# A change to a kernel

A Trainium2 kernel in raw Bass. Each change is traced through the code before it is run; then its result is given, and at the end why.

## The inputs

From the reference program:

~~~python
kernel_name = 'mk_dlrm_tower_d1_rec_r8_0976c5'
~~~

The reference program's inputs, by name, type and shape:

~~~text
dense_ctx: float32 [512, 16]
ids: int32 [512, 27]
tbl_0: float32 [125000, 128]
tbl_1: float32 [1250, 128]
tbl_2: float32 [12500, 128]
tbl_3: float32 [1000, 128]
tbl_4: float32 [1250, 128]
tbl_5: float32 [1250, 128]
tbl_6: float32 [1000, 128]
tbl_7: float32 [1000, 128]
tbl_8: float32 [1000, 128]
tbl_9: float32 [1250, 128]
tbl_10: float32 [1250, 128]
tbl_11: float32 [12500, 128]
tbl_12: float32 [1000, 128]
tbl_13: float32 [1000, 128]
tbl_14: float32 [1250, 128]
tbl_15: float32 [1250, 128]
tbl_16: float32 [12500, 128]
tbl_17: float32 [1000, 128]
tbl_18: float32 [1000, 128]
tbl_19: float32 [12500, 128]
tbl_20: float32 [1250, 128]
tbl_21: float32 [1000, 128]
tbl_22: float32 [1250, 128]
tbl_23: float32 [1250, 128]
tbl_24: float32 [1000, 128]
tbl_25: float32 [1250, 128]
tbl_26: float32 [1000, 128]
W_top1: float32 [367, 512]
b_top1: float32 [512]
W_top2: float32 [512, 256]
b_top2: float32 [256]
W_top3: float32 [256, 1]
~~~

## The kernel

This version passes the check below.

~~~python
import concourse.bass as bass
from concourse import mybir
from contextlib import ExitStack
TABLES = 27
DIM = 128
BATCH = 512
DENSE = 16
H1 = 512
H2 = 256
PAIRS = TABLES * (TABLES - 1) // 2
CHUNKS = 8
ONEHOT = [3, 6, 7, 8, 12, 13, 17, 18, 21, 24]
GATHER = [f for f in range(TABLES) if f not in ONEHOT]
SLOTS = GATHER + ONEHOT
def pair_rows():
    order = []
    for k in range(1, (TABLES - 1) // 2 + 1):
        for i in range(TABLES):
            a, b = sorted((SLOTS[i], SLOTS[(i + k) % TABLES]))
            order.append(b * (b - 1) // 2 + a)
    return order
def dlrm_tower(nc, dense_ctx, ids, onehot_ids, smalls, tables, W1, b1, W2, b2, W3, out):
    fp32 = mybir.dt.float32
    fp32r = mybir.dt.float32r
    i32 = mybir.dt.int32
    ALU = mybir.AluOpType
    ACT = mybir.ActivationFunctionType
    P = 128
    TILES = BATCH // P
    SLOT = 32
    J = P // SLOT
    GRAMS = P // J
    GROUP = 4
    NGATHER, NONE = len(GATHER), len(ONEHOT)
    GROUPS = [list(range(f, min(f + GROUP, NGATHER))) for f in range(0, NGATHER, GROUP)]
    RING = 3
    HOTS = 3
    BY_DVE = 7
    BY_ACT = CHUNKS - BY_DVE
    ROW_TILES = 2
    NG = len(GROUPS)
    PER_BANK = GRAMS // 2
    REACH = (TABLES - 1) // 2
    KC = (PAIRS + DENSE + 1 + P - 1) // P
    KLAST = PAIRS + DENSE + 1 - (KC - 1) * P
    PER_U = GRAMS // (H1 // P)
    U1, U2 = H1 // P, H2 // P
    ctx = ExitStack()
    with ctx:
        def sb(name, shape, dt=fp32):
            return ctx.enter_context(nc.sbuf_tensor(name, shape, dt))
        def ps(name, shape):
            return ctx.enter_context(nc.psum_tensor(name, shape, fp32))
        def sem(name):
            return ctx.enter_context(nc.semaphore(name))
        idx = sb("idx", [P, TILES, TABLES], i32)
        rows = sb("rows", [P, ROW_TILES, NGATHER, DIM])
        spread = sb("spread", [P, RING, BATCH], i32)
        rowI = sb("rowI", [P, CHUNKS], i32)
        row_no = sb("row_no", [P, CHUNKS])
        row_neg = sb("row_neg", [P, CHUNKS])
        small = sb("small", [P, RING, CHUNKS, DIM])
        high = sb("high", [P, 2, CHUNKS, DIM], fp32r)
        low = sb("low", [P, 2, CHUNKS, DIM], fp32r)
        hot_dve = sb("hot_dve", [P, HOTS, BY_DVE, BATCH], fp32r)
        hot_act = sb("hot_act", [P, HOTS, BY_ACT, BATCH], fp32r)
        away = sb("away", [P, BY_ACT, BATCH])
        cols = sb("cols", [P, BATCH, SLOT])
        ident = sb("ident", [P, P])
        ones = sb("ones", [P, P])
        turned = sb("turned", [P, TABLES + REACH, SLOT])
        feat = sb("feat", [P, TILES, KC * P])
        featT = sb("featT", [P, KC, P])
        w1 = sb("w1", [P, KC, H1])
        w2 = sb("w2", [P, U1, H2])
        w3 = sb("w3", [P, U2])
        b2c = sb("b2c", [P, U2])
        h1 = sb("h1", [P, U1, P])
        h2 = sb("h2", [P, U2, P])
        y = sb("y", [1, BATCH])
        psT = [ps(f"psT{i}", [P, GROUP, P]) for i in range(2)]
        psG = [ps(f"psG{i}", [P, 2, 512]) for i in range(2)]
        psA = ps("psA", [P, 512])
        psH = ps("psH", [P, U1, P])
        LAST = TILES - 1
        def gram_ps(t, g):
            o = g % PER_BANK * TABLES
            return psG[t % 2][:, g // PER_BANK, o:o + TABLES]
        psZ = psH[:, 0:KC, :]
        psH2 = psA[:, 0:H2].rearrange("p (c b) -> p c b", c=U2)
        psY = psA[0:1, H2:H2 + P]
        def ps_lookup(i):
            return psG[1][:, i % 2, :]
        ids_in = sem("ids_in")
        dense_in = sem("dense_in")
        w1_in = sem("w1_in")
        w2_in = sem("w2_in")
        spread_in = [sem(f"spread_in{i}") for i in range(RING)]
        small_in = [sem(f"small_in{i}") for i in range(RING)]
        row_ids = sem("row_ids")
        row_nos = sem("row_nos")
        high_made = sem("high_made")
        low_made = sem("low_made")
        hot_made_dve = sem("hot_made_dve")
        hot_made_act = sem("hot_made_act")
        away_made = sem("away_made")
        looked_up = sem("looked_up")
        lookup_kept = sem("lookup_kept")
        gathered = [sem(f"gathered{g}") for g in range(NG)]
        ones_set = sem("ones_set")
        ident_set = sem("ident_set")
        pads_set = sem("pads_set")
        group_turned = sem("group_turned")
        group_kept_dve = sem("group_kept_dve")
        group_kept_act = sem("group_kept_act")
        gram_done = sem("gram_done")
        blocks_turned = sem("blocks_turned")
        pairs_packed = sem("pairs_packed")
        feat_turned = sem("feat_turned")
        feat_kept = sem("feat_kept")
        h1_done = sem("h1_done")
        h1_kept = sem("h1_kept")
        h2_done = sem("h2_done")
        h2_kept = sem("h2_kept")
        y_done = sem("y_done")
        y_kept = sem("y_kept")
        y_out = sem("y_out")
        block = ctx.enter_context(nc.Block())
        def hot(i, c):
            return hot_dve[:, i % HOTS, c, :] if c < BY_DVE else hot_act[:, i % HOTS, c - BY_DVE, :]
        WARM = 17
        AFTER = [[], [0], [1], [2], [], [3], [], [4], [], [5]]
        EARLY = 1
        def by_dve(t, g):
            q = t * NG + g
            return q >= NG + EARLY and (t, g) in ((1, 3), (2, 2), (2, 4), (3, 1), (3, 3))
        def moved(dve, t, g):
            return sum(by_dve(q // NG, q % NG) == dve for q in range(t * NG + g))
        @block.sync
        def _(sp):
            sp.dma_start(idx[:, :, :], ids.rearrange("(t p) f -> p t f", p=P)).then_inc(ids_in, 16)
            def load_small(i):
                sp.dma_start(spread[:, i % RING, :], onehot_ids[i:i + 1, :].partition_broadcast(P)
                             ).then_inc(spread_in[i % RING], 16)
                sp.dma_start(small[:, i % RING, :, :], smalls[:, i, :, :]
                             ).then_inc(small_in[i % RING], 16)
            for i in range(RING):
                load_small(i)
            sp.dma_start(feat[:, :, PAIRS:PAIRS + DENSE],
                         dense_ctx.rearrange("(t p) f -> p t f", p=P)).then_inc(dense_in, 16)
            sp.dma_start(w1[:, 0:KC - 1, :],
                         W1[0:(KC - 1) * P, :].rearrange("(c p) n -> p c n", p=P)).then_inc(w1_in, 16)
            sp.dma_start(w1[0:KLAST - 1, KC - 1, :], W1[(KC - 1) * P:PAIRS + DENSE, :]).then_inc(w1_in, 16)
            sp.dma_start(w1[KLAST - 1:KLAST, KC - 1, :], b1).then_inc(w1_in, 16)
            sp.dma_start(w2[:, :, :], W2.rearrange("(c p) n -> p c n", p=P)).then_inc(w2_in, 16)
            sp.dma_start(w3[:, :], W3).then_inc(w2_in, 16)
            sp.dma_start(b2c[:, :], b2).then_inc(w2_in, 16)
            for i in range(RING, NONE):
                sp.wait_ge(low_made, i - RING + 1)
                sp.wait_ge(hot_made_dve, (i - RING + 1) * BY_DVE)
                sp.wait_ge(hot_made_act, (i - RING + 1) * BY_ACT)
                load_small(i)
            sp.wait_ge(y_kept, TILES)
            sp.dma_start(out, y[0:1, :]).then_inc(y_out, 16)
            sp.wait_ge(y_out, 16)
        @block.gpsimd
        def _(pool):
            nc.gpsimd.memset(ones[:, :], 1.0).then_inc(ones_set, 1)
            pool.wait_ge(ones_set, 1)
            nc.gpsimd.affine_select(out=ident[:, :], in_=ones[:, :], compare_op=ALU.is_equal, fill=0.0,
                                    base=0, pattern=[[-1, P]], channel_multiplier=1).then_inc(ident_set, 1)
            nc.gpsimd.iota(rowI[:, :], pattern=[[1, CHUNKS]], base=0, channel_multiplier=CHUNKS
                           ).then_inc(row_ids, 1)
            pool.wait_ge(ids_in, 16)
            for t in range(TILES):
                for g, group in enumerate(GROUPS):
                    if t > 0:
                        pool.wait_ge(gathered[g], 16 * len(group) * t)
                    if t >= ROW_TILES:
                        pool.wait_ge(group_turned, (t - ROW_TILES) * NG + g + 1)
                    for s in group:
                        f = GATHER[s]
                        pool.indirect_dma_start(rows[:, t % ROW_TILES, s, :], None, tables[f],
                                                bass.IndirectOffsetOnAxis(ap=idx[:, t, f:f + 1], axis=0)
                                                ).then_inc(gathered[g], 16)
        @block.tensor
        def _(pe):
            def turn_group(t, g):
                group = GROUPS[g]
                pe.wait_ge(gathered[g], 16 * len(group) * (t + 1))
                last = max((q for q in range(t * NG + g) if q % NG % 2 == g % 2), default=-1)
                if last >= 0 and by_dve(last // NG, last % NG):
                    pe.wait_ge(group_kept_dve, moved(True, 0, last + 1))
                elif last >= 0:
                    pe.wait_ge(group_kept_act, moved(False, 0, last + 1))
                for i, f in enumerate(group):
                    last = nc.tensor.transpose(psT[g % 2][:, i, :], rows[:, t % ROW_TILES, f, :], ident[:, :])
                last.then_inc(group_turned, 1)
            def lookup(i):
                if i >= 2:
                    pe.wait_ge(lookup_kept, i - 1)
                pe.wait_ge(high_made, i + 1)
                for c in range(CHUNKS):
                    if c < BY_DVE:
                        pe.wait_ge(hot_made_dve, i * BY_DVE + c + 1)
                    else:
                        pe.wait_ge(hot_made_act, i * BY_ACT + c - BY_DVE + 1)
                    nc.tensor.matmul(ps_lookup(i), high[:, i % 2, c, :], hot(i, c), start=(c == 0), stop=False)
                pe.wait_ge(low_made, i + 1)
                for c in range(CHUNKS):
                    last = nc.tensor.matmul(ps_lookup(i), low[:, i % 2, c, :], hot(i, c), start=False,
                                            stop=(c == CHUNKS - 1))
                last.then_inc(looked_up, 1)
            def layer1(t, units):
                if units[0] == 0:
                    pe.wait_ge(feat_kept, t + 1)
                for u in units:
                    for c in range(KC):
                        k = P if c < KC - 1 else KLAST
                        last = nc.tensor.matmul(psH[:, u, :], w1[0:k, c, u * P:(u + 1) * P], featT[0:k, c, :],
                                                start=(c == 0), stop=(c == KC - 1))
                if units[-1] == U1 - 1:
                    last.then_inc(h1_done, 1)
            def gram_products(t):
                if t == 0:
                    pe.wait_ge(lookup_kept, NONE)
                if moved(True, t + 1, 0) > 0:
                    pe.wait_ge(group_kept_dve, moved(True, t + 1, 0))
                pe.wait_ge(group_kept_act, moved(False, t + 1, 0))
                if t >= 2:
                    pe.wait_ge(blocks_turned, t - 1)
                for g in range(GRAMS):
                    if 0 < t < LAST and g % PER_U == PER_U - 1:
                        layer1(t - 1, [g // PER_U])
                    for j in range(J):
                        b = t * P + g * J + j
                        last = nc.tensor.matmul(gram_ps(t, g)[j * SLOT:(j + 1) * SLOT, :],
                                                cols[:, b, 0:SLOT], cols[:, b, 0:TABLES], start=True, stop=True)
                last.then_inc(gram_done, 1)
            def turn_feat(t):
                pe.wait_ge(pairs_packed, t + 1)
                if t > 0:
                    pe.wait_ge(h1_kept, t)
                for c in range(KC):
                    last = nc.tensor.transpose(psZ[:, c, :], feat[:, t, c * P:(c + 1) * P], ident[:, :])
                last.then_inc(feat_turned, 1)
            def layer2(t):
                pe.wait_ge(h1_kept, t + 1)
                if t > 0:
                    pe.wait_ge(y_kept, t)
                for u in range(U2):
                    for c in range(U1):
                        last = nc.tensor.matmul(psH2[:, u, :], w2[:, c, u * P:(u + 1) * P], h1[:, c, :],
                                                start=(c == 0), stop=(c == U1 - 1))
                last.then_inc(h2_done, 1)
            def layer3(t):
                pe.wait_ge(h2_kept, t + 1)
                for c in range(U2):
                    last = nc.tensor.matmul(psY, w3[:, c:c + 1], h2[:, c, :], start=(c == 0), stop=(c == U2 - 1))
                last.then_inc(y_done, 1)
            pe.wait_ge(ident_set, 1)
            for _ in range(WARM):
                nc.tensor.matmul(ps_lookup(1)[:, 0:P], ident[:, :], ones[:, :], start=True, stop=True)
            for i in range(NONE):
                lookup(i)
                for q in AFTER[i]:
                    turn_group(q // NG, q % NG)
            pe.wait_ge(pads_set, 1)
            pe.wait_ge(dense_in, 16)
            pe.wait_ge(w1_in, 48)
            pe.wait_ge(w2_in, 48)
            gram_products(0)
            for g in range(EARLY, NG):
                turn_group(1, g)
            turn_feat(0)
            gram_products(1)
            turn_group(2, 0)
            turn_group(2, 1)
            layer2(0)
            for g in range(2, NG):
                turn_group(2, g)
            turn_feat(1)
            gram_products(2)
            layer3(0)
            turn_group(3, 0)
            turn_group(3, 1)
            turn_feat(2)
            layer2(1)
            turn_group(3, 2)
            layer1(2, range(U1))
            layer3(1)
            for g in range(3, NG):
                turn_group(3, g)
            gram_products(3)
            layer2(2)
            layer3(2)
            turn_feat(3)
            layer1(3, range(U1))
            layer2(3)
            layer3(3)
        def group_cols(t, g):
            group = GROUPS[g]
            return cols[:, t * P:(t + 1) * P, group[0]:group[0] + len(group)]
        def group_ps(g):
            return psT[g % 2][:, 0:len(GROUPS[g]), :].rearrange("p f b -> p b f")
        def blocks(t, m):
            return psG[t % 2][:, :, 0:PER_BANK * TABLES].rearrange(
                "p a (g m) -> p m a g", g=PER_BANK)[:, 0:m, :, :]
        @block.vector
        def _(dve):
            nc.vector.memset(cols[:, :, TABLES:SLOT], 0.0)
            nc.vector.memset(feat[:, :, PAIRS + DENSE:PAIRS + DENSE + 1], 1.0)
            nc.vector.memset(feat[:, :, PAIRS + DENSE + 1:KC * P], 0.0).then_inc(pads_set, 1)
            def keep_group(t, g):
                dve.wait_ge(group_turned, t * NG + g + 1)
                nc.vector.tensor_copy(group_cols(t, g), group_ps(g)).then_inc(group_kept_dve, 1)
            def keep_groups(t, groups):
                for g in groups:
                    if by_dve(t, g):
                        keep_group(t, g)
            def turn_blocks(t):
                dve.wait_ge(gram_done, t + 1)
                if t > 0:
                    dve.wait_ge(pairs_packed, t)
                nc.vector.transpose(turned[:, 0:TABLES, :].rearrange("p m n -> p (m n)"), blocks(t, TABLES))
                nc.vector.transpose(turned[:, TABLES:TABLES + REACH, :].rearrange("p m n -> p (m n)"),
                                    blocks(t, REACH)).then_inc(blocks_turned, 1)
            def keep_feat(t):
                dve.wait_ge(feat_turned, t + 1)
                if t > 0:
                    dve.wait_ge(h1_done, t)
                nc.vector.tensor_copy(featT[:, :, :], psZ).then_inc(feat_kept, 1)
            def keep_y(t):
                dve.wait_ge(y_done, t + 1)
                nc.vector.tensor_copy(y[0:1, t * P:(t + 1) * P], psY).then_inc(y_kept, 1)
            def split_low(i):
                dve.wait_ge(high_made, i + 1)
                if i >= 2:
                    dve.wait_ge(looked_up, i - 1)
                nc.vector.tensor_tensor(low[:, i % 2, :, :], small[:, i % RING, :, :],
                                        high[:, i % 2, :, :].bitcast(fp32), ALU.subtract
                                        ).then_inc(low_made, 1)
            def make_hot(i):
                dve.wait_ge(spread_in[i % RING], 16 * (i // RING + 1))
                if i >= HOTS:
                    dve.wait_ge(looked_up, i - HOTS + 1)
                for c in range(BY_DVE):
                    nc.vector.tensor_scalar(hot_dve[:, i % HOTS, c, :], spread[:, i % RING, :], row_no[:, c:c + 1],
                                            None, ALU.is_equal).then_inc(hot_made_dve, 1)
            dve.wait_ge(row_ids, 1)
            nc.vector.tensor_copy(row_no[:, :], rowI[:, :])
            nc.vector.tensor_scalar(row_neg[:, :], rowI[:, :], -1.0, None, ALU.mult).then_inc(row_nos, 1)
            dve.wait_ge(row_nos, 1)
            make_hot(0)
            split_low(0)
            for i in range(NONE):
                if i + 1 < NONE:
                    make_hot(i + 1)
                    split_low(i + 1)
                for q in AFTER[i]:
                    if by_dve(q // NG, q % NG):
                        keep_group(q // NG, q % NG)
            turn_blocks(0)
            keep_groups(1, range(EARLY, NG))
            keep_feat(0)
            turn_blocks(1)
            keep_groups(2, range(NG))
            keep_feat(1)
            turn_blocks(2)
            keep_y(0)
            keep_groups(3, (0, 1))
            keep_feat(2)
            keep_groups(3, (2,))
            keep_y(1)
            keep_groups(3, range(3, NG))
            turn_blocks(3)
            keep_y(2)
            keep_feat(3)
            keep_y(3)
        @block.scalar
        def _(act):
            def keep_group(t, g):
                act.wait_ge(group_turned, t * NG + g + 1)
                nc.scalar.copy(group_cols(t, g), group_ps(g)).then_inc(group_kept_act, 1)
            def keep_round(t, r):
                if r == 0 and t >= 2:
                    act.wait_ge(blocks_turned, t - 1)
                n = ROUNDS * t + r
                act.wait_ge(gram_done, n + 1)
                for j in (0, 1):
                    last = nc.scalar.copy(gram_dst(t, r, j), gram_block(n, j))
                last.then_inc(gram_kept_act, 1)
            def keep_groups(t, groups):
                for g in groups:
                    if not by_dve(t, g):
                        keep_group(t, g)
            def pack_pairs(t):
                act.wait_ge(blocks_turned, t + 1)
                ring = turned[:, :, :].rearrange("p m n -> p (m n)")
                src = bass.AP(ring.tensor, ring.offset + SLOT, [ring.ap[0], [SLOT, REACH], [SLOT + 1, TABLES]])
                nc.scalar.copy(feat[:, t, 0:PAIRS].rearrange("p (k i) -> p k i", k=REACH), src
                               ).then_inc(pairs_packed, 1)
            def keep_h1(t):
                act.wait_ge(h1_done, t + 1)
                if t > 0:
                    act.wait_ge(h2_done, t)
                nc.scalar.activation(h1[:, :, :], psH[:, :, :], ACT.Relu).then_inc(h1_kept, 1)
            def keep_h2(t):
                act.wait_ge(h2_done, t + 1)
                if t > 0:
                    act.wait_ge(y_done, t)
                for u in range(U2):
                    last = nc.scalar.activation(h2[:, u, :], psH2[:, u, :], ACT.Relu, bias=b2c[:, u:u + 1])
                last.then_inc(h2_kept, 1)
            def split_high(i):
                act.wait_ge(small_in[i % RING], 16 * (i // RING + 1))
                if i >= 2:
                    act.wait_ge(looked_up, i - 1)
                nc.scalar.copy(high[:, i % 2, :, :], small[:, i % RING, :, :]).then_inc(high_made, 1)
            def make_hot(i):
                act.wait_ge(spread_in[i % RING], 16 * (i // RING + 1))
                if i > 0:
                    act.wait_ge(hot_made_act, i * BY_ACT)
                for c in range(BY_ACT):
                    nc.scalar.activation(away[:, c, :], spread[:, i % RING, :], ACT.Abs,
                                         bias=row_neg[:, BY_DVE + c:BY_DVE + c + 1]).then_inc(away_made, 1)
                if i >= HOTS:
                    act.wait_ge(looked_up, i - HOTS + 1)
                for c in range(BY_ACT):
                    act.wait_ge(away_made, i * BY_ACT + c + 1)
                    nc.scalar.activation(hot_act[:, i % HOTS, c, :], away[:, c, :], ACT.Relu, bias=1.0, scale=-1.0
                                         ).then_inc(hot_made_act, 1)
            def keep_lookup(i):
                act.wait_ge(looked_up, i + 1)
                nc.scalar.copy(cols[:, :, NGATHER + i], ps_lookup(i)).then_inc(lookup_kept, 1)
            act.wait_ge(ones_set, 1)
            nc.scalar.activation(h1[0:1, 0, :], ones[0:1, :], ACT.Abs)
            act.wait_ge(row_nos, 1)
            make_hot(0)
            split_high(0)
            for i in range(NONE):
                if i + 1 < NONE:
                    make_hot(i + 1)
                    split_high(i + 1)
                keep_lookup(i)
                for q in AFTER[i]:
                    if not by_dve(q // NG, q % NG):
                        keep_group(q // NG, q % NG)
            keep_groups(1, range(EARLY, 3))
            pack_pairs(0)
            keep_groups(1, range(3, NG))
            pack_pairs(1)
            keep_h1(0)
            keep_groups(2, (0, 1))
            act.wait_ge(w2_in, 48)
            keep_h2(0)
            keep_groups(2, range(2, NG))
            pack_pairs(2)
            keep_h1(1)
            keep_groups(3, (0, 1))
            keep_h2(1)
            keep_groups(3, (2,))
            keep_h1(2)
            keep_groups(3, range(3, NG))
            pack_pairs(3)
            keep_h2(2)
            keep_h1(3)
            keep_h2(3)
def kernel(**inputs):
    import numpy as np
    import concourse.bacc as bacc
    from concourse.bass_utils import run_bass_kernel_spmd
    nc = bacc.Bacc("TRN2", target_bir_lowering=False, num_devices=1)
    arrays = {}
    def given(name, a):
        arrays[name] = np.ascontiguousarray(a)
        return nc.dram_tensor(name, arrays[name].shape, mybir.dt.from_np(arrays[name].dtype),
                              kind="ExternalInput").ap()
    w = np.asarray(inputs["W_top1"])
    w = np.concatenate([w[np.array(pair_rows())], w[PAIRS:]], axis=0)
    ids = np.asarray(inputs["ids"]).reshape(-1, 4, 32, TABLES).transpose(0, 2, 1, 3).reshape(BATCH, TABLES)
    smalls = np.zeros((len(ONEHOT), 128 * CHUNKS, DIM), np.float32)
    for i, f in enumerate(ONEHOT):
        smalls[i, :len(inputs[f"tbl_{f}"])] = inputs[f"tbl_{f}"]
    smalls = smalls.reshape(len(ONEHOT), 128, CHUNKS, DIM).transpose(1, 0, 2, 3)
    args = [given("dense_dram", inputs["dense_ctx"]), given("ids_dram", ids),
            given("onehot_ids_dram", ids[:, ONEHOT].T),
            given("smalls_dram", smalls),
            [given(f"table{f}_dram", inputs[f"tbl_{f}"]) if f in GATHER else None for f in range(TABLES)],
            given("w1_dram", w), given("b1_dram", np.asarray(inputs["b_top1"]).reshape(1, H1)),
            given("w2_dram", inputs["W_top2"]),
            given("b2_dram", np.asarray(inputs["b_top2"]).reshape(H2 // 128, 128).T),
            given("w3_dram", np.asarray(inputs["W_top3"]).reshape(H2 // 128, 128).T)]
    out = nc.dram_tensor("y_dram", (1, BATCH), mybir.dt.float32, kind="ExternalOutput").ap()
    dlrm_tower(nc, *args, out)
    r = run_bass_kernel_spmd(nc, [arrays], core_ids=[0])
    return r.results[0]["y_dram"].reshape(BATCH, 1)
~~~

## The check

Each version is built for the chip and then run in the instruction-level simulator with its race detector on. The run must end, and the outputs must be finite and agree with the reference within bounds. A version can fail by a data race, a semaphore race, a deadlock, NaN or inf, wrong values, a read of memory that it has not written, or a refusal by the build. The simulator fills memory that was never written with NaN and refuses most reads of bytes that still belong to an earlier tile.

## Change 1, to the kernel above

~~~diff
--- before.py
+++ after.py
@@ -86,8 +86,12 @@
         def gram_ps(t, g):
             o = g % PER_BANK * TABLES
             return psG[t % 2][:, g // PER_BANK, o:o + TABLES]
-        psZ = psH[:, 0:KC, :]
-        psH2 = psA[:, 0:H2].rearrange("p (c b) -> p c b", c=U2)
+        def feat_ps(t, c):
+            return psH[:, c, :] if t < LAST or c == 0 else psG[LAST % 2][:, c - 1, 0:P]
+        def h1_ps(t, u):
+            return psH[:, u, :] if t < LAST else psT[u][:, 0, :] if u < 2 else psG[1 - LAST % 2][:, u - 2, 0:P]
+        def h2_ps(t, u):
+            return psA[:, u * P:(u + 1) * P] if t < LAST or u == 0 else psH[:, 1, :]
         psY = psA[0:1, H2:H2 + P]
         def ps_lookup(i):
             return psG[1][:, i % 2, :]
@@ -129,11 +133,11 @@
         def hot(i, c):
             return hot_dve[:, i % HOTS, c, :] if c < BY_DVE else hot_act[:, i % HOTS, c - BY_DVE, :]
         WARM = 17
-        AFTER = [[], [0], [1], [2], [], [3], [], [4], [], [5]]
-        EARLY = 1
+        AFTER = [[], [0], [1], [2], [], [3], [], [4], [], [5, 6]]
+        EARLY = 2
         def by_dve(t, g):
             q = t * NG + g
-            return q >= NG + EARLY and (t, g) in ((1, 3), (2, 2), (2, 4), (3, 1), (3, 3))
+            return q >= NG + EARLY and (t, g) in ((1, 4), (2, 2), (2, 4), (3, 1), (3, 3))
         def moved(dve, t, g):
             return sum(by_dve(q // NG, q % NG) == dve for q in range(t * NG + g))
         @block.sync
@@ -211,16 +215,37 @@
                     last = nc.tensor.matmul(ps_lookup(i), low[:, i % 2, c, :], hot(i, c), start=False,
                                             stop=(c == CHUNKS - 1))
                 last.then_inc(looked_up, 1)
+            def turn_feat(t):
+                pe.wait_ge(pairs_packed, t + 1)
+                if t > 0:
+                    pe.wait_ge(h1_kept, U1 * t)
+                for c in range(KC):
+                    nc.tensor.transpose(feat_ps(t, c), feat[:, t, c * P:(c + 1) * P], ident[:, :]
+                                        ).then_inc(feat_turned, 1)
             def layer1(t, units):
-                if units[0] == 0:
-                    pe.wait_ge(feat_kept, t + 1)
                 for u in units:
                     for c in range(KC):
+                        if u == 0:
+                            pe.wait_ge(feat_kept, KC * (t + 1) if t < LAST else KC * t + c + 1)
                         k = P if c < KC - 1 else KLAST
-                        last = nc.tensor.matmul(psH[:, u, :], w1[0:k, c, u * P:(u + 1) * P], featT[0:k, c, :],
+                        last = nc.tensor.matmul(h1_ps(t, u), w1[0:k, c, u * P:(u + 1) * P], featT[0:k, c, :],
                                                 start=(c == 0), stop=(c == KC - 1))
-                if units[-1] == U1 - 1:
                     last.then_inc(h1_done, 1)
+            def layer2(t, units):
+                if t > 0:
+                    pe.wait_ge(y_kept, t)
+                for u in units:
+                    for c in range(U1):
+                        if u == 0:
+                            pe.wait_ge(h1_kept, U1 * t + c + 1)
+                        last = nc.tensor.matmul(h2_ps(t, u), w2[:, c, u * P:(u + 1) * P], h1[:, c, :],
+                                                start=(c == 0), stop=(c == U1 - 1))
+                    last.then_inc(h2_done, 1)
+            def layer3(t):
+                for c in range(U2):
+                    pe.wait_ge(h2_kept, U2 * t + (c + 1 if t == LAST else U2))
+                    last = nc.tensor.matmul(psY, w3[:, c:c + 1], h2[:, c, :], start=(c == 0), stop=(c == U2 - 1))
+                last.then_inc(y_done, 1)
             def gram_products(t):
                 if t == 0:
                     pe.wait_ge(lookup_kept, NONE)
@@ -230,34 +255,17 @@
                 if t >= 2:
                     pe.wait_ge(blocks_turned, t - 1)
                 for g in range(GRAMS):
-                    if 0 < t < LAST and g % PER_U == PER_U - 1:
-                        layer1(t - 1, [g // PER_U])
+                    if 0 < t < LAST and g == PER_U // 2:
+                        turn_feat(t - 1)
+                        if t > 1:
+                            layer3(t - 2)
+                    if 0 < t < LAST and g >= PER_U and (g - PER_U) % (PER_U - 2) == 2:
+                        layer1(t - 1, [(g - PER_U) // (PER_U - 2)])
                     for j in range(J):
                         b = t * P + g * J + j
                         last = nc.tensor.matmul(gram_ps(t, g)[j * SLOT:(j + 1) * SLOT, :],
                                                 cols[:, b, 0:SLOT], cols[:, b, 0:TABLES], start=True, stop=True)
                 last.then_inc(gram_done, 1)
-            def turn_feat(t):
-                pe.wait_ge(pairs_packed, t + 1)
-                if t > 0:
-                    pe.wait_ge(h1_kept, t)
-                for c in range(KC):
-                    last = nc.tensor.transpose(psZ[:, c, :], feat[:, t, c * P:(c + 1) * P], ident[:, :])
-                last.then_inc(feat_turned, 1)
-            def layer2(t):
-                pe.wait_ge(h1_kept, t + 1)
-                if t > 0:
-                    pe.wait_ge(y_kept, t)
-                for u in range(U2):
-                    for c in range(U1):
-                        last = nc.tensor.matmul(psH2[:, u, :], w2[:, c, u * P:(u + 1) * P], h1[:, c, :],
-                                                start=(c == 0), stop=(c == U1 - 1))
-                last.then_inc(h2_done, 1)
-            def layer3(t):
-                pe.wait_ge(h2_kept, t + 1)
-                for c in range(U2):
-                    last = nc.tensor.matmul(psY, w3[:, c:c + 1], h2[:, c, :], start=(c == 0), stop=(c == U2 - 1))
-                last.then_inc(y_done, 1)
             pe.wait_ge(ident_set, 1)
             for _ in range(WARM):
                 nc.tensor.matmul(ps_lookup(1)[:, 0:P], ident[:, :], ones[:, :], start=True, stop=True)
@@ -272,31 +280,33 @@
             gram_products(0)
             for g in range(EARLY, NG):
                 turn_group(1, g)
-            turn_feat(0)
             gram_products(1)
             turn_group(2, 0)
             turn_group(2, 1)
-            layer2(0)
-            for g in range(2, NG):
+            layer2(0, (0,))
+            turn_group(2, 2)
+            turn_group(2, 3)
+            for g in range(4, NG):
                 turn_group(2, g)
-            turn_feat(1)
+            layer2(0, (1,))
             gram_products(2)
-            layer3(0)
             turn_group(3, 0)
             turn_group(3, 1)
+            layer2(1, range(U2))
+            turn_group(3, 2)
             turn_feat(2)
-            layer2(1)
-            turn_group(3, 2)
-            layer1(2, range(U1))
+            turn_group(3, 3)
             layer3(1)
-            for g in range(3, NG):
+            layer1(2, (0, 1))
+            for g in range(4, NG):
                 turn_group(3, g)
+            layer1(2, (2, 3))
             gram_products(3)
-            layer2(2)
+            layer2(2, range(U2))
+            turn_feat(3)
             layer3(2)
-            turn_feat(3)
             layer1(3, range(U1))
-            layer2(3)
+            layer2(3, range(U2))
             layer3(3)
         def group_cols(t, g):
             group = GROUPS[g]
@@ -326,10 +336,15 @@
                 nc.vector.transpose(turned[:, TABLES:TABLES + REACH, :].rearrange("p m n -> p (m n)"),
                                     blocks(t, REACH)).then_inc(blocks_turned, 1)
             def keep_feat(t):
-                dve.wait_ge(feat_turned, t + 1)
                 if t > 0:
-                    dve.wait_ge(h1_done, t)
-                nc.vector.tensor_copy(featT[:, :, :], psZ).then_inc(feat_kept, 1)
+                    dve.wait_ge(h1_done, U1 * t)
+                if t < LAST:
+                    dve.wait_ge(feat_turned, KC * (t + 1))
+                    nc.vector.tensor_copy(featT[:, :, :], psH[:, 0:KC, :]).then_inc(feat_kept, KC)
+                else:
+                    for c in range(KC):
+                        dve.wait_ge(feat_turned, KC * t + c + 1)
+                        nc.vector.tensor_copy(featT[:, c, :], feat_ps(t, c)).then_inc(feat_kept, 1)
             def keep_y(t):
                 dve.wait_ge(y_done, t + 1)
                 nc.vector.tensor_copy(y[0:1, t * P:(t + 1) * P], psY).then_inc(y_kept, 1)
@@ -366,16 +381,17 @@
             turn_blocks(1)
             keep_groups(2, range(NG))
             keep_feat(1)
+            keep_y(0)
             turn_blocks(2)
-            keep_y(0)
             keep_groups(3, (0, 1))
+            keep_groups(3, (2,))
             keep_feat(2)
-            keep_groups(3, (2,))
+            keep_groups(3, (3,))
             keep_y(1)
-            keep_groups(3, range(3, NG))
+            keep_groups(3, range(4, NG))
             turn_blocks(3)
+            keep_feat(3)
             keep_y(2)
-            keep_feat(3)
             keep_y(3)
         @block.scalar
         def _(act):
@@ -401,17 +417,22 @@
                 nc.scalar.copy(feat[:, t, 0:PAIRS].rearrange("p (k i) -> p k i", k=REACH), src
                                ).then_inc(pairs_packed, 1)
             def keep_h1(t):
-                act.wait_ge(h1_done, t + 1)
                 if t > 0:
-                    act.wait_ge(h2_done, t)
-                nc.scalar.activation(h1[:, :, :], psH[:, :, :], ACT.Relu).then_inc(h1_kept, 1)
+                    act.wait_ge(h2_done, U2 * t)
+                if t < LAST:
+                    act.wait_ge(h1_done, U1 * (t + 1))
+                    nc.scalar.activation(h1[:, :, :], psH[:, :, :], ACT.Relu).then_inc(h1_kept, U1)
+                else:
+                    for u in range(U1):
+                        act.wait_ge(h1_done, U1 * t + u + 1)
+                        nc.scalar.activation(h1[:, u, :], h1_ps(t, u), ACT.Relu).then_inc(h1_kept, 1)
             def keep_h2(t):
-                act.wait_ge(h2_done, t + 1)
                 if t > 0:
                     act.wait_ge(y_done, t)
                 for u in range(U2):
-                    last = nc.scalar.activation(h2[:, u, :], psH2[:, u, :], ACT.Relu, bias=b2c[:, u:u + 1])
-                last.then_inc(h2_kept, 1)
+                    act.wait_ge(h2_done, U2 * t + (u + 1 if t == LAST else U2))
+                    nc.scalar.activation(h2[:, u, :], h2_ps(t, u), ACT.Relu, bias=b2c[:, u:u + 1]
+                                         ).then_inc(h2_kept, 1)
             def split_high(i):
                 act.wait_ge(small_in[i % RING], 16 * (i // RING + 1))
                 if i >= 2:
@@ -446,22 +467,20 @@
                 for q in AFTER[i]:
                     if not by_dve(q // NG, q % NG):
                         keep_group(q // NG, q % NG)
-            keep_groups(1, range(EARLY, 3))
+            keep_groups(1, range(EARLY, NG))
             pack_pairs(0)
-            keep_groups(1, range(3, NG))
-            pack_pairs(1)
             keep_h1(0)
             keep_groups(2, (0, 1))
+            pack_pairs(1)
             act.wait_ge(w2_in, 48)
             keep_h2(0)
             keep_groups(2, range(2, NG))
-            pack_pairs(2)
             keep_h1(1)
             keep_groups(3, (0, 1))
+            pack_pairs(2)
             keep_h2(1)
-            keep_groups(3, (2,))
+            keep_groups(3, range(2, NG))
             keep_h1(2)
-            keep_groups(3, range(3, NG))
             pack_pairs(3)
             keep_h2(2)
             keep_h1(3)
~~~

### Trace

1. Hunks in order.
 - `psZ`/`psH2` become `feat_ps`, `h1_ps`, `h2_ps`. For t=3 they spread over psH, psT, psG and psA.
 - `AFTER` ends in `[5, 6]`, `EARLY = 2`, and `by_dve` swaps (1,3) for (1,4).
 - PE: `turn_feat`, `layer1`, `layer2`, `layer3` are rewritten with finer counts on feat_turned, h1_done, h2_done. `gram_products` now runs turn_feat(t-1), layer3(t-2) and layer1(t-1) inside. The main PE order is new.
 - DVE: `keep_feat` rewritten (increments by KC, or per chunk at t=3), with a new order.
 - ACT: `keep_h1`, `keep_h2` rewritten (h1_kept by U1, h2_kept by 1), with a new order.

2. Constants. GATHER has 17 entries, so NG=5 (4,4,4,4,1). PAIRS=351, KC=3, KLAST=112, U1=4, U2=2, GRAMS=32, PER_U=8. PSUM use is psT 1+1, psG 2+2, psA 1, psH 1, which is 8 banks, unchanged.

3. Are the retired names still used? `psZ` and `psH2` appear in no remaining line. `keep_feat` uses `psH[:, 0:KC, :]` and `keep_h2` uses `h2_ps`. `LAST` is set before the helpers. `keep_round` names undefined things but is never called. Closed.

4. Group moves. DVE groups are q=9,12,14,16,18; the rest belong to ACT. q=5 and q=6 now turn after lookup 9, and ACT keeps them in its own AFTER loop. psT reuse: (1,0) waits on q4, (1,1) on q3, (1,4) on q7 with `group_kept_act` 8. (2,0) waits on q9, DVE count 1; (2,1) on q8, ACT count 9. (2,4) follows q12, DVE count 2. (3,0) follows q14, DVE count 3; (3,1) follows q13, ACT count 12; (3,2) follows q15, ACT count 13. (3,3) follows q16, DVE count 4; (3,4) follows q17, ACT count 14. Each engine keeps its groups in rising q, so every count means the intended group. The early copies write `cols` columns of t=1 while gram 0 reads t=0, so the two are disjoint.

5. Insertion points in `gram_products`. At t=1 and t=2, g=4 runs turn_feat. Condition `(g - PER_U) % (PER_U - 2) == 2` with g>=8 selects g=10,16,22,28, so units 0,1,2,3 each run once. h1_done reaches 4 after gram 1 and 8 after gram 2.

6. Can PE stall inside gram 1? turn_feat(0) wants pairs_packed 1. ACT reaches pack_pairs(0) after keeping (1,2),(1,3), turned earlier; blocks_turned 1 needs gram_done 1, already past. layer1(0) wants feat_kept 3; DVE does turn_blocks(0), (1,4), keep_feat(0) with feat_turned 3, all before turn_blocks(1). No cycle here.

7. Middle trip, between gram 1 and gram 2. ACT: keep_h1(0) on h1_done 4, then (2,0),(2,1), pack_pairs(1), keep_h2(0) on h2_done 2. PE issues layer2(0,(1,)) only after turn_group(2,4), and ACT has not yet kept (2,3). Does turn_group(2,4) need that? It needs q12, kept by DVE after turn_blocks(1), so PE proceeds and h2_done reaches 2. In gram 2, turn_feat(1) wants pairs_packed 2 and h1_kept 4, and layer3(0) wants h2_kept 2; all come from ACT work before its keep_h1(1). DVE keep_feat(1) then keep_y(0) precede turn_blocks(2), and both are fed inside gram 2. It runs through.

8. After gram 2. layer2(1) wants y_kept 1 and h1_kept 5..8: keep_h1(1) waits h1_done 8, h2_done 2. turn_group(3,2) waits on (3,0), which ACT keeps before pack_pairs(2). turn_feat(2) wants pairs_packed 3; turn_blocks(2) precedes it on DVE. turn_group(3,3) wants (3,1), kept before keep_feat(2). layer3(1) wants h2_kept 4: ACT has keep_h2(1) next, with h2_done 4 and y_done 1. layer1(2) wants feat_kept 9. turn_group(3,4) wants (3,2), kept after keep_h2(1). gram 3 wants DVE 5, ACT 15, blocks_turned 2. All are reachable.

9. psH and psA ownership for t<3. psH: turn_feat(t) waits `h1_kept, U1 * t`; layer1 waits feat_kept before overwriting; keep_h1 waits all four h1_done. psA: layer2 waits y_kept, and the preceding layer3 has already waited h2_kept, so ACT's reads of psA are over. layer2(0,(0,)) leaves h2_done at 1, yet keep_h2(0) waits for 2, so ACT does not read psA while unit 1 is being written. The Trainium skill's PSUM page makes a shared bank and quadrant a collision even on disjoint columns, and this wait covers that.

10. Last tile, turn_feat(3). Chunk 0 goes to psH, chunks 1 and 2 to psG[1] banks 0 and 1. Who last read psG[1]? turn_blocks(3). PE waits pairs_packed 4, which ACT gives after blocks_turned 4. DVE reads chunk c after feat_turned 9+c+1 while PE writes a different bank. featT reuse waits h1_done 12. Safe.

11. layer1(3) targets psT[0], psT[1], psG[0] banks 0 and 1. psT readers (3,4) and (3,3) finished under gram 3's waits; psG[0]'s reader turn_blocks(2) precedes pairs_packed 3. Unit 0 waits feat_kept 10,11,12 and the later units follow on PE. ACT reads unit u after h1_done 12+u+1, one bank per unit, with h1 free by h2_done 6.

12. layer2(3): unit 0 in psA after y_kept 3; unit 1 in psH[:,1]. psH's last reader, keep_feat chunk 0, gave feat_kept 10. ACT reads psA after h2_done 7 while PE writes psH. layer3(3) writes psY in psA: c=0 waits h2_kept 7, after ACT left psA; c=1 waits 8. h2 reuse waits y_done 3. DVE keep_feat(3) then keep_y(2) feeds y_kept 3, and layer3(2) needs only h2_kept 6, so there is no cycle.

13. Accumulation flags. Could a `start=True` in a shared bank clear an open group? Every group in psH, psA or psG[0] stops before another begins in that bank; the inserted gram matmuls lie in psG. Finished data survives, since only bits are cleared.

14. Increments `KC` and `U1` on a compute instruction. The Trainium skill says compute semaphores increment by 1. Is 3 or 4 refused? No printed line shows a refusal. Each semaphore has one incrementing engine and the `wait_ge` thresholds are consistent, so this stays a small doubt.

15. Weighing. No unordered access or cycle was found. The riskiest new access is turn_feat(3) writing psG[1], closed by `pe.wait_ge(pairs_packed, t + 1)`. The residual doubt is the increment size. The forecast is a pass.

Verdict before the run: it passes the check (chance of passing: 88 in 100).

### Result

The version passed the check.

## Why change 1 passed

A near version failed with a data race:

~~~text
PsumBankConflict: PSUM bank conflict (core 0): PE WRITE(psA) and the earlier Activation READ(psA) both use PSUM bank 6, partitions 0-31, and nothing orders them: the earlier instruction is Activation instruction #53 and engine PE is only synchronized with Activation instructions through #52.
Prior Instruction I-1680 : ACT Activation wait:S[h2_done]>=2 out=[dt.float32@h2_set+128:[[256, 128], [1, 128]]] in=[dt.float32@psA_set+128:[[512, 128], [1, 128]], dt.float32@b2c_set+1:[[2, 128], [1, 1]], 1, 0] func=ActivationFunctionType.Relu  update:S[h2_kept]++1
[cut]
~~~

From that version to this one (the hunks that bear on the fault; 8 others are left out):

~~~diff
--- before.py
+++ after.py
@@ -225,4 +232,19 @@
                                                 start=(c == 0), stop=(c == KC - 1))
                     last.then_inc(h1_done, 1)
+            def layer2(t, units):
+                if t > 0:
+                    pe.wait_ge(y_kept, t)
+                for u in units:
+                    for c in range(U1):
+                        if u == 0:
+                            pe.wait_ge(h1_kept, U1 * t + c + 1)
+                        last = nc.tensor.matmul(h2_ps(t, u), w2[:, c, u * P:(u + 1) * P], h1[:, c, :],
+                                                start=(c == 0), stop=(c == U1 - 1))
+                    last.then_inc(h2_done, 1)
+            def layer3(t):
+                for c in range(U2):
+                    pe.wait_ge(h2_kept, U2 * t + (c + 1 if t == LAST else U2))
+                    last = nc.tensor.matmul(psY, w3[:, c:c + 1], h2[:, c, :], start=(c == 0), stop=(c == U2 - 1))
+                last.then_inc(y_done, 1)
             def gram_products(t):
                 if t == 0:
@@ -241,26 +267,4 @@
                                                 cols[:, b, 0:SLOT], cols[:, b, 0:TABLES], start=True, stop=True)
                 last.then_inc(gram_done, 1)
-            def turn_feat(t):
-                pe.wait_ge(pairs_packed, t + 1)
-                if t > 0:
-                    pe.wait_ge(h1_kept, U1 * t)
-                for c in range(KC):
-                    nc.tensor.transpose(feat_ps(t, c), feat[:, t, c * P:(c + 1) * P], ident[:, :]
-                                        ).then_inc(feat_turned, 1)
-            def layer2(t):
-                if t > 0:
-                    pe.wait_ge(y_kept, t)
-                for u in range(U2):
-                    for c in range(U1):
-                        if u == 0:
-                            pe.wait_ge(h1_kept, U1 * t + c + 1)
-                        last = nc.tensor.matmul(h2_ps(t, u), w2[:, c, u * P:(u + 1) * P], h1[:, c, :],
-                                                start=(c == 0), stop=(c == U1 - 1))
-                    last.then_inc(h2_done, 1)
-            def layer3(t):
-                for c in range(U2):
-                    pe.wait_ge(h2_kept, U2 * t + c + 1)
-                    last = nc.tensor.matmul(psY, w3[:, c:c + 1], h2[:, c, :], start=(c == 0), stop=(c == U2 - 1))
-                last.then_inc(y_done, 1)
             pe.wait_ge(ident_set, 1)
             for _ in range(WARM):
~~~

The PSUM bank holding `psA` is the fragile place. For t<3 both halves of layer 2 sit in `psA`, and `psY = psA[0:1, H2:H2 + P]` shares that bank. `keep_h2` now increments `h2_kept` once per half, so the count shows when only the first half has been read.

The line that holds is `pe.wait_ge(h2_kept, U2 * t + (c + 1 if t == LAST else U2))`: for t=0 both matmuls wait for 2, for t=2 for 6, so ACT's second read is over before PE writes `psY`. At t=3 the c=0 wait is 7, which suffices because `h2_ps(3, 1)` is `psH[:, 1, :]` and only the first half is read from `psA`.

The near version has `pe.wait_ge(h2_kept, U2 * t + c + 1)`. Its c=0 matmul of layer3(0) passes at 1. The message names I-1680, the read of `psA_set+128` into `h2_set+128` with `h2_done>=2`, which is the second half at t=0; PE is synchronized through Activation #52 and the read is #53. The printed part of the message does not name the PE writer, but being synchronized through #52 and not #53 means that PE has passed a wait for 1 and not yet one for 2, and in the printed lines only that matmul writes `psA` between the two.

The rule comes from the message and the PSUM page: two engines collide on a bank and quadrant even at disjoint columns.

The trace in hindsight. The forecast was right. Step 9 carries the verdict together with step 7's "layer3(0) wants h2_kept 2" and step 12's c=0 wait of 7, which recounts correctly. Step 9 takes up layer2's writes and treats layer3's wait only in passing, without quoting the `U2` threshold for t<3 that keeps `psY` off ACT's second read; step 15 names `turn_feat(3)` as the riskiest access instead. The result settles step 14's doubt for the build and simulator: increments of `KC` and `U1` on compute instructions are accepted there. On a chip this is not run.

To carry over. When a completion count is split per piece, check each consumer that writes the same PSUM bank and quadrant as the pieces that another engine is still reading: it must wait for the last read from that bank and quadrant, even when its own data is ready sooner and its columns are disjoint.
